# A change to a kernel

A Trainium2 kernel in raw Bass. Each change is traced through the code before it is run; then its result is given, and at the end why.

## The inputs

From the reference program:

~~~python
kernel_name = 'mk_decoder_postln_d4_seqx_r8_cb5e9e'
~~~

The reference program's inputs, by name, type and shape:

~~~text
x: float32 [32, 128, 128]
ctx_768: float32 [32, 77, 96]
mask_BxS_bf1: bool [32, 128]
mask_BxS2_bf1: bool [32, 77]
L0_attn_W_Q: float32 [32, 128, 32]
L0_attn_W_K: float32 [32, 128, 32]
L0_attn_W_V: float32 [256, 128, 1]
L0_attn_W_O: float32 [256, 1, 128]
L0_attn_b_Q: float32 [32, 32]
L0_attn_b_K: float32 [32, 32]
L0_attn_b_V: float32 [256, 1]
L0_attn_virtual_k: float32 [16, 32, 32]
L0_attn_virtual_v: float32 [16, 256, 1]
L0_xattn_Wq: float32 [128, 512]
L0_xattn_Wk: float32 [96, 512]
L0_xattn_Wv: float32 [96, 512]
L0_xattn_Wo: float32 [512, 128]
L0_xattn_bo: float32 [128]
L0_ffn_norm_scale: float32 [128]
L0_ffn_gate_w: float32 [128, 8]
L0_ffn_gate_b: float32 [8]
L0_ffn_mlp1_w: float32 [8, 128, 512]
L0_ffn_mlp1_b: float32 [8, 512]
L0_ffn_mlp2_w: float32 [8, 256, 128]
L0_ffn_mlp2_b: float32 [8, 128]
L1_attn_Wq: float32 [128, 128]
L1_attn_bq: float32 [128]
L1_attn_Wk: float32 [128, 128]
L1_attn_bk: float32 [128]
L1_attn_Wv: float32 [128, 128]
L1_attn_bv: float32 [128]
L1_attn_Wo: float32 [128, 128]
L1_attn_bo: float32 [128]
L1_xattn_w_q: float32 [128, 128]
L1_xattn_b_q: float32 [128]
L1_xattn_w_k: float32 [96, 128]
L1_xattn_b_k: float32 [128]
L1_xattn_w_v: float32 [96, 128]
L1_xattn_b_v: float32 [128]
L1_xattn_w_o: float32 [128, 128]
L1_xattn_b_o: float32 [128]
L1_ffn_router_w: float32 [128, 8]
L1_ffn_w1: float32 [8, 128, 128]
L1_ffn_w2: float32 [8, 128, 128]
L1_ffn_shared_gate_up: float32 [128, 256]
L1_ffn_shared_down: float32 [128, 128]
L1_ffn_shared_gate_w: float32 [128, 1]
L2_attn_Wq: float32 [128, 1024]
L2_attn_Wk: float32 [128, 1024]
L2_attn_Wv: float32 [128, 1024]
L2_attn_Wg: float32 [128, 1024]
L2_attn_bg: float32 [1024]
L2_attn_Wo: float32 [1024, 128]
L2_attn_ln1_w: float32 [128]
L2_attn_ln1_b: float32 [128]
L2_attn_ln2_w: float32 [128]
L2_attn_ln2_b: float32 [128]
L2_attn_W1: float32 [128, 512]
L2_attn_b1: float32 [512]
L2_attn_W2: float32 [512, 128]
L2_attn_b2: float32 [128]
L2_xattn_Wq: float32 [128, 128]
L2_xattn_Wk: float32 [96, 128]
L2_xattn_Wv: float32 [96, 128]
L2_xattn_W_film_in: float32 [128, 256]
L2_xattn_b_film_in: float32 [256]
L2_xattn_W_film_out: float32 [128, 256]
L2_xattn_b_film_out: float32 [256]
L2_xattn_g_norm_in: float32 [128]
L2_xattn_b_norm_in: float32 [128]
L2_xattn_g_norm_out: float32 [128]
L2_xattn_b_norm_out: float32 [128]
L2_xattn_g_ffn: float32 [128]
L2_xattn_b_ffn: float32 [128]
L2_xattn_W1: float32 [128, 512]
L2_xattn_b1: float32 [512]
L2_xattn_W2: float32 [512, 128]
L2_xattn_b2: float32 [128]
L2_xattn_log_dt: float32 [128]
L2_xattn_A_re: float32 [128, 64]
L2_xattn_A_im: float32 [128, 64]
L2_xattn_C_re: float32 [128, 64]
L2_xattn_C_im: float32 [128, 64]
L2_xattn_D_skip: float32 [128]
L2_xattn_mod_gate: float32 []
L2_ffn_Wg: float32 [128, 8]
L2_ffn_W1: float32 [8, 128, 512]
L2_ffn_b1: float32 [8, 512]
L2_ffn_W2: float32 [8, 512, 128]
L2_ffn_b2: float32 [8, 128]
L3_attn_Wq: float32 [128, 128]
L3_attn_bq: float32 [128]
L3_attn_Wk: float32 [128, 128]
L3_attn_bk: float32 [128]
L3_attn_Wv: float32 [128, 128]
L3_attn_bv: float32 [128]
L3_xattn_Wq: float32 [128, 128]
L3_xattn_bq: float32 [128]
L3_xattn_Wk: float32 [128, 96]
L3_xattn_bk: float32 [128]
L3_xattn_Wv: float32 [128, 96]
L3_xattn_bv: float32 [128]
L3_xattn_Wo: float32 [128, 128]
L3_xattn_bo: float32 [128]
L3_ffn_scale: float32 [128]
L3_ffn_centroids: float32 [8, 128]
L3_ffn_up_w: float32 [8, 128, 512]
L3_ffn_down_w: float32 [8, 256, 128]
~~~

## The kernel

This version passes the check below. Parts that the changes do not touch are left out, as marked.

~~~python
import math
from collections import namedtuple
from contextlib import ExitStack, contextmanager
import concourse.bass as bass
from concourse import mybir
ACT = mybir.ActivationFunctionType
ALU = mybir.AluOpType
AXX = mybir.AxisListType.X
F32 = mybir.dt.float32
U8 = mybir.dt.uint8
BF16 = mybir.dt.bfloat16
B_ALL = 32
P = 128
NB = 8
GB = 4
NG = NB // GB
GT = GB * P
L = 77
# ... lines 19 to 39 left out
def bc(ap, shape):
    return ap.broadcast_to(shape)
def pe_transpose4(nc, tiles, bank, ident):
    for j, t in enumerate(tiles):
        ins = nc.tensor.transpose(bank[:, j * P:(j + 1) * P], t, ident)
    return ins
def dve_ln_stats(nc, dve, E, s, k, src):
    st, mv = E.ln_stats[k % 8], E.ln_mv[k % 8]
    for b in range(GB):
        ins = nc.vector.bn_stats(st[:, b, :], src[:, b, :])
    ins.then_inc(s.ln_stats, 1)
    dve.wait_ge(s.ln_stats, k + 1)
    for b in range(GB):
        ins = nc.vector.bn_aggr(mv[:, b, :], st[:, b, :])
    ins.then_inc(s.ln_var, 1)
def dve_ln_apply(nc, dve, E, s, k, src, dst, scale=None, shift=None):
    mv, rstd = E.ln_mv[k % 8], E.ln_rstd[k % 8]
    dve.wait_ge(s.ln_std, k + 1)
    nc.vector.reciprocal(rstd[:], E.ln_std[k % 8][:]).then_inc(s.ln_rstd, 1)
    dve.wait_ge(s.ln_rstd, k + 1)
    for b in range(GB):
        ins = nc.vector.tensor_scalar(dst[:, b, :], src[:, b, :], mv[:, b, 0:1], rstd[:, b:b + 1],
                                      ALU.subtract, ALU.mult)
    if scale is not None:
        ins.then_inc(s.ln_core, 1)
        dve.wait_ge(s.ln_core, 2 * k + 1)
        ins = nc.vector.tensor_tensor(dst, dst, bc(scale.unsqueeze(1), [P, GB, P]), ALU.mult)
        ins.then_inc(s.ln_core, 1)
        dve.wait_ge(s.ln_core, 2 * k + 2)
        ins = nc.vector.tensor_tensor(dst, dst, bc(shift.unsqueeze(1), [P, GB, P]), ALU.add)
    return ins
def dve_layernorm(nc, dve, E, s, k, src, dst, scale=None, shift=None):
# ... lines 72 to 75 left out
def act_layernorm(nc, act, E, s, k):
    act.wait_ge(s.ln_var, k + 1)
    nc.scalar.activation(E.ln_std[k % 8][:], E.ln_mv[k % 8][:, :, 1], ACT.Sqrt,
                         bias=E.eps5[:]).then_inc(s.ln_std, 1)
# ... lines 80 to 85 left out
    mv, rstd = E.ln_mv[k % 8], E.ln_rstd[k % 8]
    dve.wait_ge(s.ln_rstd, k + 1)
    for b in range(GB):
        ins = nc.vector.tensor_scalar(dst[:, b, :], src[:, b, :], mv[:, b, 0:1], rstd[:, b:b + 1], ALU.subtract, ALU.mult)
# ... lines 90 to 97 left out
EXP_LN = "natural_log_exp_and_others"
LN = " ln_stats ln_var ln_std ln_rstd ln_core"
def grp(x, g):
    return x[:, g * GB:(g + 1) * GB, :]
def alloc_common(nc, ctx, E):
    def t(n, s, d=F32):
        return ctx.enter_context(nc.sbuf_tensor(n, s, d))
    E.x_all = t("x_res", [P, B_ALL, P]); E.ctx_all = t("ctx_T", [DC, B_ALL, L])
    E.vmask_all = t("vmask8", [P, B_ALL, L], U8); E.tmask_all = t("tmask8", [P, B_ALL], U8)
    E.act_warm = t("act_warm", [P, 1])
    E.ln_stats = [t(f"ln_stats{i}", [P, GB, 6]) for i in range(8)]
    E.ln_mv = [t(f"ln_mv{i}", [P, GB, 2]) for i in range(8)]
    E.ln_std = [t(f"ln_std{i}", [P, GB]) for i in range(8)]
    E.ln_rstd = [t(f"ln_rstd{i}", [P, GB]) for i in range(8)]
    E.ps = ctx.enter_context(nc.psum_tensor("banks", [P, 8, 512], F32))
    def scratch(c):
        return lambda n, s: c.enter_context(nc.sbuf_tensor(f"{n}_{nc.next_id()}", s, F32))
    E.scratch = scratch
def l0_attn(nc, E):
    W, PS = E.w, E.ps
    NB = B_ALL
    H, D, DV, VK = 32, 32, 8, 16
    K = P + VK
# ... lines 121 to 125 left out
    PB = 2
    NP = NB // PB
    PTOK = PB * P
# ... lines 129 to 132 left out
    FIRST = ["X", "K0", "Q0", "V", "K1", "Q1", "K2", "Q2", "K3", "Q3"]
    def due(n):
        return [(item, n // NPR + 1) for item in TAKE[n % NPR]] if n // NPR + 1 < NP else []
    with sublayer(nc, "cst vkc one xt_ps xt kq_ps raw flip0 flip1 cosm sinm rot v_ps v s_ps mx sub ex pt_ps pt z_ps shuf lnz rz zt o_ps res" + LN) as (s, ctx):
        sb = E.scratch(ctx)
        XT = sb("XT", [P, 2, PTOK])
        QT = sb("QT", [P, 2, NJ, PTOK]); KT = sb("KT", [P, 2, NJ, PB, K])
# ... lines 140 to 147 left out
        order = [(item, 0) for item in FIRST]
# ... lines 149 to 177 left out
        with nc.Block() as block:
# ... lines 179 to 279 left out
            def _(act):
                nc.scalar.preload_act_table_set(EXP_LN)
                def take(item, p):
                    if item == "V":
                        return
                    bank = ring(item, p)
                    if item == "X":
                        act.wait_ge(s.xt_ps, p + 1)
                        if p >= 2:
                            act.wait_ge(s.kq_ps, 8 * (p - 1))
                            act.wait_ge(s.v_ps, p - 1)
                        nc.scalar.copy(XT[:, p % 2, :], bank[:, 0:PTOK]).then_inc(s.xt, 1)
                        return
                    r, a = int(item[1]), int(item[0] == "Q")
                    q = NR * p + r
                    act.wait_ge(s.kq_ps, 2 * q + a + 1)
                    if q >= 2:
                        act.wait_ge(flips[q % 2], 128 * (q // 2))
                        act.wait_ge(s.cosm, 2 * (q - 1))
                    bias = W.bq if a else W.bk
                    for jj in range(2):
                        ins = nc.scalar.activation(RAW[:, q % 2, a, jj, :], bank[:, jj * PTOK:(jj + 1) * PTOK], ACT.Identity,
                                                   bias=bias[:, 2 * r + jj:2 * r + jj + 1])
                    ins.then_inc(s.raw, 1)
# ... lines 304 to 355 left out
            def _(dve):
# ... lines 357 to 367 left out
                def turn(q):
                    dve.wait_ge(flips[q % 2], 128 * (q // 2 + 1))
                    f = FL[:, q % 2].rearrange("p a j (b q) -> p (a j b) q", b=PB)
                    nc.vector.tensor_tensor(f, f, bc(E.sin.unsqueeze(1), [P, 8, P]), ALU.mult).then_inc(s.sinm, 1)
# ... lines 372 to 423 left out
def l0_xattn(nc, E, prefetch=()):
    W, PS = E.w, E.ps
# ... lines 426 to 431 left out
    with sublayer(nc, "xt_ps xt u_ps ua ud vz pz rb s_ps mx sub ex sm rz nm pt_ps pt zt_ps zt o_ps res w_ld" + LN) as (s, ctx):
        sb = E.scratch(ctx)
        QT = sb("QT", [P, NJ, NB * P]); KT = sb("KT", [P, NJ, NB, 2, L]); VA = sb("VA", [P, NB, H * D])
# ... lines 435 to 447 left out
        def done(eng, u):
# ... lines 449 to 602 left out
def moe(nc, E, kind, prefetch=(), store=None):
    W, PS = E.w, E.ps
    NB = B_ALL
    NG = NB // GB
    rms = kind in ("swiglu", "gated")
    NE = 8
# ... lines 609 to 641 stand in the diff
        m2 = sb("m2", [P, 2, PB]); ms = sb("ms", [P, 2, PB]); rstd = sb("rr", [P, 2, PB]); std = sb("sd", [P, 2, PB])
        RST = sb("RST", [P, 2, PB, 6]); RMV = sb("RMV", [P, 2, PB, 2])
        LG = sb("LG", [P, PB, 16]); M8 = sb("M8", [P, PB, 8]); RP = sb("RP", [P, PB, 16])
        XS = sb("XS", [P, PB, NE]); EX = sb("EX", [P, PB, NE]); SEL = sb("SEL", [P, PB, NE]); SX = sb("SX", [P, PB, NE])
        DEN = sb("DEN", [P, PB]); WT = sb("WT", [P, NB, NL]); WTT = sb("WTT", [NE, 2, GT])
        GATE = sb("GATE", [P, PB]) if shared else None; GL = sb("GL", [P, PB]) if shared else None
# ... lines 648 to 653 stand in the diff
            return PS[:, 6 + place[item] % 2, :]
        def side_free(pe, item):
            k = place[item] - 2
# ... lines 657 to 667 left out
            else:
                pe.wait_ge(s.accb, n + 1)
        with nc.Block() as block:
            @block.tensor
            def _(pe):
# ... lines 673 to 679 stand in the diff
                def logits(gp):
                    pe.wait_ge(s.xt, 2 * gp + 2)
                    side_free(pe, f"L{gp}")
                    for i in range(PB):
                        t = gp * PB + i
                        ins = nc.tensor.matmul(side(f"L{gp}")[:, i * NL:(i + 1) * NL], XT[:, t * P:(t + 1) * P], W.gw, start=True, stop=True)
                    ins.then_inc(s.lg_ps, 1)
                    if kind == "gated" and gp == 0:
                        pe.wait_ge(s.cn, 1)
                        side_free(pe, "C0")
                        nc.tensor.matmul(side("C0")[:, 0:NE], HALF[:], CN[:], start=True, stop=True).then_inc(s.cn_ps, 1)
                def up(u):
# ... lines 692 to 695 left out
                    for j in range(nblk[u]):
                        q = first[u] + j
                        if q >= 4:
                            p = q - 4
                            pu = max(i for i in range(U) if first[i] <= p)
# ... lines 701 to 705 left out
                            elif kind == "gated":
                                if pj % 2 == 0:
                                    pe.wait_ge(s.act_done, p // 2 + 1)
                                else:
                                    pe.wait_ge(s.dve_h, p // 2 + 1)
                            elif units[pu][0] < NE:
                                pe.wait_ge(s.act_done, pu + 1)
# ... lines 713 to 719 stand in the diff
                            w = W.w1[:, e, :]
                        elif kind == "gelu":
                            w = W.w1[:, e, j * P:(j + 1) * P]
                        elif kind == "swiglu":
                            w = W.w1[:, e, j % 2, (j // 2) * P:(j // 2 + 1) * P]
# ... lines 725 to 728 left out
                def down(u):
                    e, g = units[u]
                    if kind == "swiglu":
                        pe.wait_ge(s.gl2, 2 * u + 2)
                    elif kind == "gated":
                        pe.wait_ge(s.dve_h, 2 * u + 2)
                    elif kind == "gelu":
                        pe.wait_ge(s.act_done, 4 * u + 4)
                    elif e < NE:
                        pe.wait_ge(s.act_done, u + 1)
# ... lines 739 to 745 stand in the diff
                        w2 = [W.w2[:, e, j, :] for j in range(hb)]
                    for b in range(GB):
                        for j in range(len(w2)):
                            ins = nc.tensor.matmul(PS[:, 4 + u % 2, b * P:(b + 1) * P],
                                                   HT[:, u % 2, j, b * P:(b + 1) * P], w2[j],
                                                   start=j == 0, stop=j == len(w2) - 1)
                    ins.then_inc(s.y_ps, 1)
                def spread_weights(gp):
                    pe.wait_ge(s.wt, gp + 1)
                    for g in (2 * gp, 2 * gp + 1):
                        side_free(pe, f"W{g}")
                        for b in range(GB):
                            ins = nc.tensor.transpose(side(f"W{g}")[0:NE, b * P:(b + 1) * P], WT[:, g * GB + b, :], E.ident)
                        ins.then_inc(s.wtT_ps, 1)
                def bias(gp):
                    for g in (2 * gp, 2 * gp + 1):
                        pe.wait_ge(s.wtT, g + 1)
                        side_free(pe, f"B{g}")
                        for b in range(GB):
                            ins = nc.tensor.matmul(side(f"B{g}")[:, b * P:(b + 1) * P], WTT[:, g % 2, b * P:(b + 1) * P], W.b2, start=True, stop=True)
                        ins.then_inc(s.b2_ps, 1)
                turn(0)
                logits(0)
                up(0)
# ... lines 770 to 785 stand in the diff
                    sp.dma_start(dst, part).then_inc(s.w_ld, 16)
                if prefetch:
# ... lines 788 to 794 stand in the diff
            def _(act):
                def root(gp):
                    act.wait_ge(s.rm_ms, gp + 1)
# ... lines 798 to 815 stand in the diff
                        act.wait_ge(s.y_ps, u - 1)
                    if kind == "gelu":
                        for j in range(4):
                            act.wait_ge(s.h_ps, first[u] + j + 1)
                            ins = nc.scalar.activation(HT[:, u % 2, j, :], PS[:, (first[u] + j) % 4, :], ACT.Gelu,
                                                       bias=W.b1[:, e, j:j + 1]).then_inc(s.act_done, 1)
# ... lines 822 to 829 left out
                    elif kind == "gated":
                        for j in range(2):
                            k = 2 * u + j
                            act.wait_ge(s.h_ps, first[u] + 2 * j + 1)
                            if k >= 2:
                                act.wait_ge(s.dve_h, k - 1)
                            nc.scalar.activation(T1[:, k % 2, :], PS[:, (first[u] + 2 * j) % 4, :], ACT.Silu).then_inc(s.act_done, 1)
                    else:
                        for j in range(2):
                            k = 2 * u + j
                            act.wait_ge(s.glu, k + 1)
# ... lines 841 to 888 stand in the diff
                    dve.wait_ge(s.rm_var, gp + 1)
# ... lines 890 to 906 stand in the diff
                        nc.vector.tensor_tensor(LG[:, :, 0:NE], logits, bc(W.gb.unsqueeze(1), [P, PB, NE]), ALU.add).then_inc(s.lg, 1)
                    elif kind == "gated":
                        if gp == 0:
                            dve.wait_ge(s.cn_ps, 1)
                            nc.vector.tensor_copy(CNR[:], side("C0")[:, 0:NE]).then_inc(s.cn_row, 1)
                            dve.wait_ge(s.cn_row, 1)
                        nc.vector.tensor_tensor(LG[:, :, 0:NE], logits, bc(CNR[:].unsqueeze(1), [P, PB, NE]), ALU.add).then_inc(s.lg, 1)
                    else:
                        if shared:
                            nc.vector.tensor_copy(GL[:], logits[:, :, NE])
                        nc.vector.tensor_copy(LG[:, :, 0:NE], logits[:, :, 0:NE]).then_inc(s.lg, 1)
                    dve.wait_ge(s.lg, gp + 1)
                    for i in range(PB):
                        ins = nc.vector.max(M8[:, i, :], LG[:, i, 0:NE])
                    ins.then_inc(s.m8, 1)
# ... lines 922 to 927 stand in the diff
                        ins = nc.vector.match_replace(RP[:, i, :], M8[:, i, :], LG[:, i, :], 2 * NEG)
                    ins.then_inc(s.rep, 1)
                    dve.wait_ge(s.rep, gp + 1)
                    if kind == "gated":
# ... lines 932 to 948 stand in the diff
                        dve.wait_ge(s.y_ps, u - 1)
                    if kind == "gated":
                        for j in range(2):
                            k = 2 * u + j
                            dve.wait_ge(s.h_ps, first[u] + 2 * j + 2)
                            dve.wait_ge(s.act_done, k + 1)
# ... lines 955 to 980 left out
                def combine(u):
                    e, g = units[u]
                    dve.wait_ge(s.y_ps, u + 1)
                    if e == 0:
                        dve.wait_ge(s.wt, g // 2 + 1)
                        if double:
                            dve.wait_ge(s.two, g // 2 + 1)
                    for b in range(GB):
                        t = g * GB + b
                        ins = nc.vector.scalar_tensor_tensor(R[:, t, :], PS[:, 4 + u % 2, b * P:(b + 1) * P], WT[:, t, e:e + 1],
                                                             R[:, t, :], ALU.mult, ALU.add)
                    ins.then_inc(s.acc, 1)
                def add_bias(gp):
                    for g in (2 * gp, 2 * gp + 1):
                        dve.wait_ge(s.b2_ps, g + 1)
                        nc.vector.tensor_tensor(grp(R, g), grp(R, g), side(f"B{g}").rearrange("p (b d) -> p b d", b=GB), ALU.add).then_inc(s.accb, 1)
                def weight_rows(gp):
                    for g in (2 * gp, 2 * gp + 1):
                        dve.wait_ge(s.wtT_ps, g + 1)
                        nc.vector.tensor_copy(WTT[:, g % 2, :], side(f"W{g}")[0:NE, :]).then_inc(s.wtT, 1)
                nc.vector.memset(LG[:, :, NE:16], NEG)
                if kind == "gated":
                    nc.vector.memset(HALF[:], -0.5)
                    nc.vector.tensor_tensor(CN[:], W.gw, W.gw, ALU.mult).then_inc(s.cn, 1)
                if kind == "swiglu":
                    nc.vector.tensor_copy(b1p[:], W.b1[:, :, 0, :])
# ... lines 1007 to 1051 stand in the diff
def l3_ffn(nc, E, **kw): moe(nc, E, "gated", **kw)
def l1_attn(nc, E):
    W, PS = E.w, E.ps
    H, D = 16, 8
    with sublayer(nc, "xt_ps xt qk_ps v_ps neg pos ex q v kv_ps kvm ks kvd n_ps den rz zn zt_ps zt o_ps rb res" + LN) as (s, ctx):
        sb = E.scratch(ctx)
        NEGP = sb("NEG", [P, 2 * NG, GT]); Q = sb("Q", [P, 2 * NG, GT])
        V = sb("V", [P, NB, P + 1])
# ... lines 1060 to 1179 left out
def xattn16(nc, E, prefetch=()):
    W, PS = E.w, E.ps
    NB = B_ALL
    NG = NB // GB
# ... lines 1184 to 1188 left out
    with sublayer(nc, "xt_ps xt k_ps k kd v_ps v one q_ps q s_ps mx sub ex pt_ps pt z_ps rz zt o_ps rb res w_ld" + LN) as (s, ctx):
        sb = E.scratch(ctx)
        XT = sb("XT", [P, 2, GT]); QT = sb("QT", [P, 2, GT]); KT = sb("KT", [P, 2, GB, L]); KD = sb("KD", [P, 2, GB, 4, L])
# ... lines 1192 to 1196 left out
        order = [("X", 0), ("K", 0), ("V", 0), ("Q", 0)]
# ... lines 1198 to 1255 left out
                        ins = nc.tensor.transpose(bank_of("T", k)[0:L, c * P:(c + 1) * P], SM[:, t % 3, 4 * c + a, :], E.ident)
# ... lines 1257 to 1405 left out
    W, PS = E.w, E.ps
    NG = B_ALL // GB
# ... lines 1408 to 1424 left out
        sb = E.scratch(ctx)
# ... lines 1426 to 1728 left out
def ffn(nc, E, post_norm=False, coming=()):
    W, PS = E.w, E.ps
    NH = 4
    with sublayer(nc, "xn xt_ps xt h_ps hid y_ps xr res po pr c_ld" + LN) as (s, ctx):
        sb = E.scratch(ctx)
# ... lines 1734 to 1800 left out
def l2_tail(nc, E, A, M, u_dram, fo_dram):
    PS = E.ps
    NG = B_ALL // GB
# ... lines 1804 to 1808 left out
    units = []
# ... lines 1810 to 1819 left out
    with sublayer(nc, "st_a var_a ln_a rs_a nm_a xn st_o var_o ln_o rs_o nm_o ex_ st_i var_i ln_i rs_i nm_i xi "
                      "prep mb tm tx xt hid h_ps y_ps rx0 rx res te xe k_ps k v_ps v q_ps q s_ps sc m8 wk sub ex nx den rden wh aw a_ps at "
                      "c_ps ct f_ps fc fb u1 u2 aff su0 su1 sf0 sf1") as (s, ctx):
        sb = E.scratch(ctx)
# ... lines 1824 to 1830 left out
        U = sb("U", [P, 2, GB, P]); F = sb("F", [P, 2, GB, 4 * P])
# ... lines 1832 to 1837 left out
        R = E.r_all
# ... lines 1839 to 1861 left out
        with nc.Block() as block:
# ... lines 1863 to 1924 left out
                def turn(g):
                    o = begin("TX", g)
                    pe.wait_ge(s.xn, g + 1)
                    pe_transpose4(nc, [XN[:, b, :] for b in range(GB)], o, E.ident).then_inc(s.tx, 1)
# ... lines 1929 to 1950 left out
                def root(kind, g):
                    c, _, var, lnv, rs, _ = ln[kind]
                    act.wait_ge(var, g + 1)
                    nc.scalar.activation(LV[:, c, g % 2], MV[:, c, g % 2, :, 1], ACT.Ln, bias=E.eps5[:]).then_inc(lnv, 1)
                    act.wait_ge(lnv, g + 1)
                    nc.scalar.activation(RS[:, c, g % 2], LV[:, c, g % 2], ACT.Exp, scale=-0.5).then_inc(rs, 1)
# ... lines 1957 to 2068 left out
            def _(dve):
                def stats(kind, g, src):
                    c, st, var, _, _, nm = ln[kind]
# ... lines 2072 to 2096 left out
                def weigh(g):
                    o = g % 2
                    dve.wait_ge(s.ex, g + 1)
                    nc.vector.scalar_tensor_tensor(EX[:, o], WK[:], GONE, EX[:, o], ALU.is_equal, ALU.mult).then_inc(s.nx, 1)
                    dve.wait_ge(s.nx, g + 1)
                    nc.vector.tensor_reduce(DEN[:, o], EX[:, o], AXX, ALU.add).then_inc(s.den, 1)
                    dve.wait_ge(s.den, g + 1)
                    nc.vector.reciprocal(DEN[:, o], DEN[:, o]).then_inc(s.rden, 1)
                    dve.wait_ge(s.rden, g + 1)
                    if g >= 2:
                        dve.wait_ge(s.aw, g - 1)
                    nc.vector.tensor_tensor(WH[:, o], DEN[:, o], bc(TM[:, g * GB:(g + 1) * GB].unsqueeze(1), [P, H, GB]), ALU.mult).then_inc(s.wh, 1)
# ... lines 2109 to 2151 left out
def s4d_kernel(nc, E, k_dram, prefetch=()):
    W = E.w
# ... lines 2154 to 2157 left out
        sb = E.scratch(ctx)
# ... lines 2159 to 2276 left out
def s4d_conv(nc, E, k_dram, u_dram, y_dram, prefetch):
    PS = E.ps
    DCH = 16
    NCH = P // DCH
    with sublayer(nc, "u_ld t_ld0 t_ld1 ur_ps ur y_ps y y_st w_ld") as (s, ctx):
        sb = E.scratch(ctx)
        U = sb("U", [P, B_ALL, P]); Y = sb("Y", [P, B_ALL, P]); T = sb("T", [P, 2, DCH, P]); UR = sb("UR", [P, B_ALL, P])
# ... lines 2284 to 2321 left out
def l2_xattn_out(nc, E, half, coming=()):
# ... lines 2323 to 2331 left out
    ffn(nc, E, post_norm=True, coming=coming)
def l3_attn(nc, E):
    W = E.w
    PS = E.ps
    with sublayer(nc, "xt_ps xt qk_ps qk v_ps v s_ps mx sub ex pt_ps pt z_ps rz zn res" + LN) as (s, ctx):
        sb = E.scratch(ctx)
        QT = sb("QT", [P, 2, GT]); KT = sb("KT", [P, 2, GT]); VA = sb("VA", [P, 2, GB, P + 1])
# ... lines 2339 to 2437 left out
        E = Environment()
        E.weights = {}
# ... lines 2440 to 2482 left out
        E.ident, E.ones_row, E.eps5, E.eps6, E.one = c["ident"], c["ones_row"], c["eps5"], c["eps6"], c["one"]
        E.ln2_20, E.headmask, E.flip, E.mask4 = c["ln2_20"], c["headmask"], c["flip"], c["mask4"]
        c, later = consts(top, "a_")
        E.blockmask = c["blockmask"]
        E.gla_sum, E.gla_after, E.gla_upto, E.gla_tril = c["gla_sum"], c["gla_after"], c["gla_upto"], c["gla_tril"]
# ... lines 2488 to 2533 left out
        E.r_all = region[:, RESID:RESID + B_ALL * P].rearrange("p (b d) -> p b d", b=B_ALL)
# ... lines 2535 to 2547 left out
def layout(i):
    import numpy as np
    col = lambda v: v.reshape(-1, 1)
    row = lambda v: v.reshape(1, -1)
    rep = lambda v: np.broadcast_to(v.reshape(1, -1), (P, v.size))
    split = lambda w: w.reshape(w.shape[0] // P, P, w.shape[1]).transpose(1, 0, 2)
    esplit = lambda w: w.reshape(w.shape[0], w.shape[1] // P, P, w.shape[2]).transpose(2, 0, 1, 3)
    d = {}
    def put(layer, **arrays):
        for k, a in arrays.items():
            d[f"{layer}__{k}"] = a
# ... lines 2559 to 2572 left out
    wo[:, :, 0] = g("W_O")[:, 0, :][perm].reshape(4, 8, 8, P)
    put("l0_attn", **l0, wv=g("W_V")[:, :, 0].T[:, perm], bv=rep(g("b_V").reshape(-1)[perm]), wo=wo.reshape(4, P, P).transpose(1, 0, 2),
        vk=vk.reshape(P, 8, 16), vv=vv.reshape(P, 4, P))
# ... lines 2576 to 2582 stand in the diff
    put("l1_attn", wq=g("Wq").T, wk=g("Wk").T, wv=g("Wv").T, wo=g("Wo").T, bq=col(g("bq")), bk=row(g("bk")), bv=rep(g("bv")), bo=rep(g("bo")))
    g = lambda n: i["L1_xattn_" + n]
    put("l1_xattn", wq=g("w_q"), wk=g("w_k"), wv=g("w_v"), wo=g("w_o"), bq=col(g("b_q")), bk=col(g("b_k")), bv=rep(g("b_v")), bo=rep(g("b_o")))
    g = lambda n: i["L1_ffn_" + n]
    put("l1_ffn", gw=np.concatenate([g("router_w"), g("shared_gate_w")], 1), w1=g("w1").transpose(1, 0, 2), w2=g("w2").transpose(1, 0, 2),
# ... lines 2588 to 2601 left out
    put("l2_ffn", gw=g("Wg"), w1=g("W1").transpose(1, 0, 2), b1=g("b1").reshape(8, 4, P).transpose(2, 0, 1), w2=esplit(g("W2")), b2=g("b2"))
    g = lambda n: i["L3_attn_" + n]
    put("l3_attn", wq=g("Wq").T, wk=g("Wk").T, wv=g("Wv").T, bq=col(g("bq")), bk=col(g("bk")), bv=rep(g("bv")))
# ... lines 2605 to 2611 stand in the diff
    d["tmask"] = i["mask_BxS_bf1"].view(np.uint8).T
    return {k: np.ascontiguousarray(a) for k, a in d.items()} | shape_constants()
def shape_constants():
# ... lines 2615 to 2651 left out
~~~

## The check

Each version is built for the chip and then run in the instruction-level simulator with its race detector on. The run must end, and the outputs must be finite and agree with the reference within bounds. A version can fail by a data race, a semaphore race, a deadlock, NaN or inf, wrong values, a read of memory that it has not written, or a refusal by the build. The simulator fills memory that was never written with NaN and refuses most reads of bytes that still belong to an earlier tile.

## Change 1, to the kernel above

~~~diff
--- before.py
+++ after.py
@@ -609,33 +609,37 @@
     blocks = {"swiglu": 4, "silu": 1, "gelu": 4, "gated": 4}[kind]
     hb = {"swiglu": 2, "silu": 1, "gelu": 4, "gated": 2}[kind]
     shared = kind == "silu"
-    units = [(e, g) for e in range(NE) for g in range(NG)]
-    if shared:
-        units += [(NE, g) for g in range(NG)]
-    U = len(units)
     NL = NE + 1 if shared else NE
     NPAIR = NG // 2
+    S = 2 * NL
+    units = [(e, 2 * gp + i) for gp in range(NPAIR) for e in range(NL) for i in range(2)]
+    U = len(units)
     PB = 2 * GB
     nblk = [2 if (shared and e == NE) else blocks for e, g in units]
     first = [sum(nblk[:u]) for u in range(U)]
     eps = {"swiglu": E.eps5, "gated": E.eps6}.get(kind)
     double = kind in ("swiglu", "gated")
     has_b2 = kind in ("swiglu", "gelu")
+    spill = kind == "swiglu"
     R = E.x
+    def slot(u):
+        gp, k = divmod(u, S)
+        return k, gp - 1 if gp else None, gp if gp < NPAIR else None, gp + 1 if gp + 1 < NPAIR else None
     order = ["T0", "T1", "L0"] + (["C0"] if kind == "gated" else [])
-    for u in range(1, 2 * NPAIR + 2):
-        if u % 2 == 1 and u // 2 + 1 < NPAIR:
-            order += [f"T{u + 1}", f"T{u + 2}"]
-        if has_b2 and u % 2 == 1 and u >= 3:
-            order += [f"B{u - 3}", f"B{u - 2}"]
-        if u % 2 == 1 and u // 2 + 1 < NPAIR:
-            order += [f"L{u // 2 + 1}"]
-        if has_b2 and u % 2 == 0:
-            order += [f"W{u - 2}", f"W{u - 1}"]
+    for u in range(1, U):
+        k, _, here, coming = slot(u)
+        if has_b2 and k == 5:
+            order += [f"W{2 * here}", f"W{2 * here + 1}"]
+        if has_b2 and k == 7:
+            order += [f"B{2 * here}", f"B{2 * here + 1}"]
+        if k == 8 and coming is not None:
+            order += [f"T{2 * coming}", f"T{2 * coming + 1}"]
+        if k == 10 and coming is not None:
+            order += [f"L{coming}"]
     place = {item: k for k, item in enumerate(order)}
     with sublayer(nc, "rm_stats rm_var rm_m2 rm_ms rm_std rm_rstd tn two xt_ps xt cn cn_ps cn_row lg_ps lg lgz m8 m8m rep sel sub ex "
                       "selx den rden wt wt_ps wtT_ps wtT b2_ps accb b1 "
-                      "xo w_ld st h_ps act_done dve_h glu sig gs gl2 y_ps acc" + LN) as (s, ctx):
+                      "xo xo2 w_ld st h_ps act_done dve_h glu sig gs gl2 y_ps yw acc badd f_st rm_var2 f_var f_ln f_rs f_nm gate1 gate2") as (s, ctx):
         sb = E.scratch(ctx)
         XT = sb("XT", [P, NB * P])
         TN = sb("TN", [P, 2, PB, P]) if rms else None
@@ -648,6 +652,9 @@
         HT = sb("HT", [P, 2, hb, GT])
         T1 = sb("T1", [P, 2, GT]); T2 = sb("T2", [P, 2, GT]); T3 = sb("T3", [P, 2, GT])
         CN = sb("CN", [P, NE]); CNR = sb("CNR", [P, NE]); HALF = sb("HALF", [P, P]) if kind == "gated" else None
+        FST = sb("FST", [P, PB, 6]); FMV = sb("FMV", [P, PB, 2]); FLV = sb("FLV", [P, PB]); FRS = sb("FRS", [P, PB]); FNM = sb("FNM", [P, PB])
+        T4 = sb("T4", [P, 2, GT]) if spill else None
+        BB = sb("BB", [P, 2, GT]) if spill else None
         b1p = sb("b1p", [P, NE, 2]) if kind == "swiglu" else None
         b1lin = sb("b1l", [P, NE, 2]) if kind == "swiglu" else None
         def side(item):
@@ -673,7 +680,7 @@
                 def turn(gp):
                     for g in (2 * gp, 2 * gp + 1):
                         if rms:
-                            pe.wait_ge(s.tn, gp + 1)
+                            pe.wait_ge(s.tn, g + 1)
                         side_free(pe, f"T{g}")
                         src = [TN[:, gp % 2, (g % 2) * GB + b, :] for b in range(GB)] if rms else [E.x[:, g * GB + b, :] for b in range(GB)]
                         pe_transpose4(nc, src, side(f"T{g}"), E.ident).then_inc(s.xt_ps, 1)
@@ -713,7 +720,7 @@
                             elif pj == 0:
                                 pe.wait_ge(s.act_done, pu + 1)
                             else:
-                                pe.wait_ge(s.dve_h, pu - NE * NG + 1)
+                                pe.wait_ge(s.dve_h, units[pu][1] + 1)
                         if shared and e == NE:
                             w = W.sgu[:, j * P:(j + 1) * P]
                         elif kind == "silu":
@@ -739,7 +746,7 @@
                     else:
                         pe.wait_ge(s.dve_h, g + 1)
                     if u >= 2:
-                        pe.wait_ge(s.acc, u - 1)
+                        pe.wait_ge(s.yw if spill else s.acc, u - 1)
                     if kind == "silu":
                         w2 = [W.sd[:] if e == NE else W.w2[:, e, :]]
                     else:
@@ -770,16 +777,16 @@
                 for u in range(1, U + 1):
                     if u < U:
                         up(u)
-                    ahead = u // 2 + 1
-                    if u % 2 == 1 and ahead < NPAIR:
-                        turn(ahead)
-                    if has_b2 and u % 2 == 1 and 3 <= u <= 2 * NPAIR + 1:
-                        bias((u - 3) // 2)
+                    k, _, here, coming = slot(u)
+                    if has_b2 and k == 5:
+                        spread_weights(here)
+                    if has_b2 and k == 7:
+                        bias(here)
+                    if k == 8 and coming is not None:
+                        turn(coming)
                     down(u - 1)
-                    if u % 2 == 1 and ahead < NPAIR:
-                        logits(ahead)
-                    if has_b2 and u % 2 == 0 and u <= 2 * NPAIR:
-                        spread_weights(u // 2 - 1)
+                    if k == 10 and coming is not None:
+                        logits(coming)
             @block.sync
             def _(sp):
                 for dst, part in prefetch:
@@ -788,7 +795,10 @@
                     sp.wait_ge(s.w_ld, 16 * len(prefetch))
                 if store is not None:
                     for g in range(NG):
-                        sp.wait_ge(s.xo, g + 1)
+                        if g < NG - 1:
+                            sp.wait_ge(s.xo, g + 1)
+                        else:
+                            sp.wait_ge(s.xo2, 1)
                         sp.dma_start(store[:, g * GB:(g + 1) * GB], grp(E.x, g)).then_inc(s.st, 16)
                     sp.wait_ge(s.st, 16 * NG)
             @block.scalar
@@ -798,18 +808,61 @@
                     nc.scalar.activation(std[:, gp % 2], ms[:, gp % 2], ACT.Ln, bias=eps[:]).then_inc(s.rm_std, 1)
                     act.wait_ge(s.rm_std, gp + 1)
                     nc.scalar.activation(rstd[:, gp % 2], std[:, gp % 2], ACT.Exp, scale=-0.5).then_inc(s.rm_rstd, 1)
+                def scale_rows(g):
+                    o = (g // 2) % 2
+                    act.wait_ge(s.rm_rstd, g // 2 + 1)
+                    if g >= 4:
+                        act.wait_ge(s.xt_ps, g - 3)
+                    for b in range(GB):
+                        i = (g % 2) * GB + b
+                        ins = nc.scalar.activation(TN[:, o, i, :], E.x[:, g * GB + b, :], ACT.Identity, scale=rstd[:, o, i:i + 1])
+                    ins.then_inc(s.tn, 1)
                 def take(gp):
                     for g in (2 * gp, 2 * gp + 1):
                         act.wait_ge(s.xt_ps, g + 1)
-                        nc.scalar.copy(XT[:, g * GT:(g + 1) * GT], side(f"T{g}")).then_inc(s.xt, 1)
+                        if rms:
+                            nc.scalar.activation(XT[:, g * GT:(g + 1) * GT], side(f"T{g}"), ACT.Identity, scale=W.scale).then_inc(s.xt, 1)
+                        else:
+                            nc.scalar.copy(XT[:, g * GT:(g + 1) * GT], side(f"T{g}")).then_inc(s.xt, 1)
                 def soften(gp):
                     act.wait_ge(s.sub, gp + 1)
                     nc.scalar.activation(EX[:], XS[:], ACT.Exp).then_inc(s.ex, 1)
                     if shared:
-                        nc.scalar.activation(GATE[:], GL[:], ACT.Sigmoid).then_inc(s.ex, 1)
+                        nc.scalar.activation(GATE[:], GL[:], ACT.Exp, scale=-1.0).then_inc(s.ex, 1)
+                def final_root(gp):
+                    act.wait_ge(s.f_var, gp + 1)
+                    nc.scalar.activation(FLV[:], FMV[:, :, 1], ACT.Ln, bias=E.eps5[:]).then_inc(s.f_ln, 1)
+                    act.wait_ge(s.f_ln, gp + 1)
+                    nc.scalar.activation(FRS[:], FLV[:], ACT.Exp, scale=-0.5).then_inc(s.f_rs, 1)
+                def final_apply(g):
+                    act.wait_ge(s.f_nm, g // 2 + 1)
+                    for b in range(GB):
+                        i = (g % 2) * GB + b
+                        x = E.x[:, g * GB + b, :]
+                        ins = nc.scalar.activation(x, x, ACT.Identity, bias=FNM[:, i:i + 1], scale=FRS[:, i:i + 1])
+                    ins.then_inc(s.xo, 1)
+                def weigh(u):
+                    e, g = units[u]
+                    act.wait_ge(s.y_ps, u + 1)
+                    if e == 0:
+                        act.wait_ge(s.wt, g // 2 + 1)
+                    if u >= 2:
+                        act.wait_ge(s.acc, u - 1)
+                    for b in range(GB):
+                        ins = nc.scalar.activation(T4[:, u % 2, b * P:(b + 1) * P], PS[:, 4 + u % 2, b * P:(b + 1) * P], ACT.Identity,
+                                                   scale=WT[:, g * GB + b, e:e + 1])
+                    ins.then_inc(s.yw, 1)
+                def save_bias(gp):
+                    for g in (2 * gp, 2 * gp + 1):
+                        act.wait_ge(s.b2_ps, g + 1)
+                        if g >= 2:
+                            act.wait_ge(s.badd, g - 1)
+                        nc.scalar.copy(BB[:, g % 2, :], side(f"B{g}")).then_inc(s.accb, 1)
+                nc.scalar.preload_act_table_set(EXP_LN)
                 if rms:
-                    nc.scalar.preload_act_table_set(EXP_LN)
                     root(0)
+                    for g in range(2):
+                        scale_rows(g)
                 take(0)
                 for u, (e, g) in enumerate(units):
                     if u >= 2 and kind in ("gelu", "silu"):
@@ -841,48 +894,91 @@
                             if k >= 2:
                                 act.wait_ge(s.gs, k - 1)
                             nc.scalar.activation(T2[:, k % 2, :], T1[:, k % 2, :], ACT.Sigmoid, scale=1.702).then_inc(s.sig, 1)
-                    if u % 2 == 0 and u // 2 < NPAIR:
-                        if kind != "silu" and (kind != "gated" or u // 2 + 1 < NPAIR):
-                            nc.scalar.preload_act_table_set(EXP_LN)
-                        if kind != "gated":
-                            soften(u // 2)
-                        if rms and u // 2 + 1 < NPAIR:
-                            root(u // 2 + 1)
-                    if u % 2 == 0 and u // 2 + 1 < NPAIR:
-                        take(u // 2 + 1)
-                    last = u - (U - NG)
-                    if last == NG // 2 + 1:
-                        for n in range(NG // 2):
-                            act_layernorm(nc, act, E, s, n)
-                for n in range(NG // 2, NG):
-                    act_layernorm(nc, act, E, s, n)
+                    if spill and u:
+                        weigh(u - 1)
+                    k, done, here, coming = slot(u)
+                    if u == 0 and kind != "gated":
+                        nc.scalar.preload_act_table_set(EXP_LN)
+                        soften(0)
+                    if k == 5:
+                        nc.scalar.preload_act_table_set(EXP_LN)
+                        if rms and coming is not None:
+                            root(coming)
+                            scale_rows(2 * coming)
+                        if done is not None:
+                            final_root(done)
+                    if k == 6 and rms and coming is not None:
+                        scale_rows(2 * coming + 1)
+                    if k == 8 and spill:
+                        save_bias(here)
+                    if k == 9 and coming is not None:
+                        take(coming)
+                    if k in (10, 11) and done is not None:
+                        final_apply(2 * done + k - 10)
+                    if k == 12 and kind != "gated" and coming is not None:
+                        nc.scalar.preload_act_table_set(EXP_LN)
+                        soften(coming)
+                if spill:
+                    weigh(U - 1)
+                nc.scalar.preload_act_table_set(EXP_LN)
+                final_root(NPAIR - 1)
+                final_apply(NG - 2)
             @block.gpsimd
             def _(pool):
                 def twice(gp):
-                    pool.wait_ge(s.tn, gp + 1)
+                    pool.wait_ge(s.tn, 2 * gp + 2)
                     x = E.x[:, gp * PB:(gp + 1) * PB, :]
                     nc.gpsimd.tensor_tensor(x, x, x, ALU.add).then_inc(s.two, 1)
+                def centre(gp):
+                    pool.wait_ge(s.f_rs, gp + 1)
+                    nc.gpsimd.tensor_tensor(FNM[:], FNM[:], FRS[:], ALU.mult).then_inc(s.f_nm, 1)
+                def add_rows(u):
+                    e, g = units[u]
+                    pool.wait_ge(s.yw, u + 1)
+                    if e == 0:
+                        pool.wait_ge(s.two, g // 2 + 1)
+                    elif u >= 2:
+                        pool.wait_ge(s.acc, u - 1)
+                    if has_b2 and u % S in (10, 11):
+                        pool.wait_ge(s.badd, g + 1)
+                    x = grp(R, g)
+                    nc.gpsimd.tensor_tensor(x, x, T4[:, u % 2, :].rearrange("p (b d) -> p b d", b=GB), ALU.add).then_inc(s.acc, 1)
+                def add_saved(gp):
+                    for g in (2 * gp, 2 * gp + 1):
+                        pool.wait_ge(s.accb, g + 1)
+                        x = grp(R, g)
+                        nc.gpsimd.tensor_tensor(x, x, BB[:, g % 2, :].rearrange("p (b d) -> p b d", b=GB), ALU.add).then_inc(s.badd, 1)
                 if double:
                     twice(0)
-                if kind == "swiglu":
-                    for u, (e, g) in enumerate(units):
+                for u in range(U):
+                    k, done, here, coming = slot(u)
+                    if spill:
                         for j in range(2):
-                            k = 2 * u + j
-                            pool.wait_ge(s.sig, k + 1)
-                            nc.gpsimd.tensor_tensor(T1[:, k % 2, :], T1[:, k % 2, :], T2[:, k % 2, :], ALU.mult).then_inc(s.gs, 1)
-                        if u % 2 == 0 and u // 2 + 1 < NPAIR:
-                            twice(u // 2 + 1)
-                elif double:
-                    for gp in range(1, NPAIR):
-                        twice(gp)
+                            q = 2 * u + j
+                            pool.wait_ge(s.sig, q + 1)
+                            nc.gpsimd.tensor_tensor(T1[:, q % 2, :], T1[:, q % 2, :], T2[:, q % 2, :], ALU.mult).then_inc(s.gs, 1)
+                        if u:
+                            add_rows(u - 1)
+                    if k == 6 and done is not None:
+                        centre(done)
+                    if k == 9 and spill:
+                        pool.wait_ge(s.acc, u)
+                        add_saved(here)
+                    if k == 10 and double and coming is not None:
+                        twice(coming)
+                if spill:
+                    add_rows(U - 1)
+                centre(NPAIR - 1)
             @block.vector
             def _(dve):
-                def rms_norm(gp):
+                def rms_stats(gp, half):
                     o = gp % 2
-                    for i in range(PB):
+                    for i in range(half * GB, half * GB + GB):
                         ins = nc.vector.bn_stats(RST[:, o, i, :], E.x[:, gp * PB + i, :])
                     ins.then_inc(s.rm_stats, 1)
-                    dve.wait_ge(s.rm_stats, gp + 1)
+                def rms_sum(gp):
+                    o = gp % 2
+                    dve.wait_ge(s.rm_stats, 2 * gp + 2)
                     for i in range(PB):
                         ins = nc.vector.bn_aggr(RMV[:, o, i, :], RST[:, o, i, :])
                     ins.then_inc(s.rm_var, 1)
@@ -890,17 +986,25 @@
                     nc.vector.tensor_tensor(m2[:, o], RMV[:, o, :, 0], RMV[:, o, :, 0], ALU.mult).then_inc(s.rm_m2, 1)
                     dve.wait_ge(s.rm_m2, gp + 1)
                     nc.vector.tensor_tensor(ms[:, o], m2[:, o], RMV[:, o, :, 1], ALU.add).then_inc(s.rm_ms, 1)
-                def rms_apply(gp):
-                    o = gp % 2
-                    dve.wait_ge(s.rm_rstd, gp + 1)
-                    if gp >= 2:
-                        dve.wait_ge(s.xt_ps, 2 * gp - 2)
+                def final_stats(g):
+                    if spill:
+                        dve.wait_ge(s.acc, (g // 2 + 1) * S - 1 + g % 2)
+                        dve.wait_ge(s.badd, g + 1)
+                    if g % 2 == 0 and g:
+                        dve.wait_ge(s.f_rs, g // 2)
+                    for b in range(GB):
+                        ins = nc.vector.bn_stats(FST[:, (g % 2) * GB + b, :], R[:, g * GB + b, :])
+                    ins.then_inc(s.f_st, 1)
+                def final_sum(gp):
+                    dve.wait_ge(s.f_st, 2 * gp + 2)
+                    if gp:
+                        dve.wait_ge(s.xo, 2 * gp)
                     for i in range(PB):
-                        ins = nc.vector.scalar_tensor_tensor(TN[:, o, i, :], E.x[:, gp * PB + i, :], rstd[:, o, i:i + 1], W.scale,
-                                                             ALU.mult, ALU.mult)
-                    ins.then_inc(s.tn, 1)
-                def route(gp):
-                    wt = WT[:, gp * PB:(gp + 1) * PB, :]
+                        ins = nc.vector.bn_aggr(FMV[:, i, :], FST[:, i, :])
+                    ins.then_inc(s.rm_var2, 1)
+                    dve.wait_ge(s.rm_var2, gp + 1)
+                    nc.vector.tensor_scalar(FNM[:], FMV[:, :, 0], -1.0, None, ALU.mult).then_inc(s.f_var, 1)
+                def pick(gp):
                     dve.wait_ge(s.lg_ps, gp + 1)
                     logits = side(f"L{gp}")[:, 0:PB * NL].rearrange("p (t e) -> p t e", e=NL)
                     if kind == "swiglu":
@@ -922,6 +1026,8 @@
                     dve.wait_ge(s.m8, gp + 1)
                     if kind != "gated":
                         nc.vector.tensor_tensor(XS[:], LG[:, :, 0:NE], bc(M8[:, :, 0:1], [P, PB, NE]), ALU.subtract).then_inc(s.sub, 1)
+                def mark(gp):
+                    wt = WT[:, gp * PB:(gp + 1) * PB, :]
                     nc.vector.memset(M8[:, :, (1 if kind == "gated" else 2):8], NEG).then_inc(s.m8m, 1)
                     dve.wait_ge(s.m8m, gp + 1)
                     for i in range(PB):
@@ -932,17 +1038,26 @@
                         nc.vector.tensor_tensor(wt[:, :, 0:NE], RP[:, :, 0:NE], LG[:, :, 0:NE], ALU.not_equal).then_inc(s.wt, 1)
                     else:
                         nc.vector.tensor_tensor(SEL[:], RP[:, :, 0:NE], LG[:, :, 0:NE], ALU.not_equal).then_inc(s.sel, 1)
-                        dve.wait_ge(s.sel, gp + 1)
-                        dve.wait_ge(s.ex, (2 if shared else 1) * (gp + 1))
-                        nc.vector.tensor_tensor(SX[:], EX[:], SEL[:], ALU.mult).then_inc(s.selx, 1)
-                        dve.wait_ge(s.selx, gp + 1)
-                        nc.vector.tensor_reduce(DEN[:], SX[:] if kind == "swiglu" else EX[:], AXX, ALU.add).then_inc(s.den, 1)
-                        dve.wait_ge(s.den, gp + 1)
-                        nc.vector.reciprocal(DEN[:], DEN[:]).then_inc(s.rden, 1)
-                        dve.wait_ge(s.rden, gp + 1)
-                        if shared:
-                            nc.vector.tensor_copy(wt[:, :, NE], GATE[:])
-                        nc.vector.tensor_tensor(wt[:, :, 0:NE], SX[:], bc(DEN[:].unsqueeze(2), [P, PB, NE]), ALU.mult).then_inc(s.wt, 1)
+                def share(gp):
+                    wt = WT[:, gp * PB:(gp + 1) * PB, :]
+                    if kind == "gated":
+                        return
+                    dve.wait_ge(s.sel, gp + 1)
+                    dve.wait_ge(s.ex, (2 if shared else 1) * (gp + 1))
+                    nc.vector.tensor_tensor(SX[:], EX[:], SEL[:], ALU.mult).then_inc(s.selx, 1)
+                    if shared:
+                        nc.vector.tensor_scalar(GATE[:], GATE[:], 1.0, None, ALU.add).then_inc(s.gate1, 1)
+                    dve.wait_ge(s.selx, gp + 1)
+                    nc.vector.tensor_reduce(DEN[:], SX[:] if kind == "swiglu" else EX[:], AXX, ALU.add).then_inc(s.den, 1)
+                    if shared:
+                        dve.wait_ge(s.gate1, gp + 1)
+                        nc.vector.reciprocal(wt[:, :, NE], GATE[:]).then_inc(s.gate2, 1)
+                    dve.wait_ge(s.den, gp + 1)
+                    nc.vector.reciprocal(DEN[:], DEN[:]).then_inc(s.rden, 1)
+                    dve.wait_ge(s.rden, gp + 1)
+                    if shared:
+                        dve.wait_ge(s.gate2, gp + 1)
+                    nc.vector.tensor_tensor(wt[:, :, 0:NE], SX[:], bc(DEN[:].unsqueeze(2), [P, PB, NE]), ALU.mult).then_inc(s.wt, 1)
                 def hidden(u):
                     e, g = units[u]
                     if u >= 2 and kind in ("gated", "swiglu"):
@@ -1007,45 +1122,57 @@
                     nc.vector.tensor_scalar(b1lin[:], W.b1[:, :, 1, :], 1.0, None, ALU.add).then_inc(s.b1, 1)
                     dve.wait_ge(s.b1, 1)
                 if rms:
-                    rms_norm(0)
-                    rms_apply(0)
+                    for half in range(2):
+                        rms_stats(0, half)
+                    rms_sum(0)
                 hidden(0)
-                if kind == "swiglu":
+                if spill:
                     gate(0)
-                if rms:
-                    rms_norm(1)
-                route(0)
-                if rms:
-                    rms_apply(1)
+                pick(0)
+                mark(0)
+                share(0)
                 for u in range(1, U + 1):
                     if u < U:
                         hidden(u)
-                    if u >= 2:
-                        dve.wait_ge(s.acc, u - 1)
-                    combine(u - 1)
-                    if kind == "swiglu" and u < U:
+                    if not spill:
+                        if u >= 3:
+                            dve.wait_ge(s.acc, u - 2)
+                        combine(u - 1)
+                    k, done, here, coming = slot(u)
+                    if rms and coming is not None and k in (1, 2):
+                        rms_stats(coming, k - 1)
+                    if rms and coming is not None and k == 3:
+                        rms_sum(coming)
+                    if done is not None and here is not None and k in (2, 3):
+                        if not spill:
+                            dve.wait_ge(s.acc, done * S + S)
+                        final_stats(2 * done + k - 2)
+                    if done is not None and here is not None and k == 4:
+                        final_sum(done)
+                    if has_b2 and k == 6:
+                        weight_rows(here)
+                    if has_b2 and not spill and k == 9:
+                        dve.wait_ge(s.acc, u)
+                        add_bias(here)
+                        dve.wait_ge(s.accb, 2 * here + 2)
+                    if coming is not None and k == 11:
+                        pick(coming)
+                    if coming is not None and k == 12:
+                        mark(coming)
+                    if coming is not None and k == 13:
+                        share(coming)
+                    if spill and u < U:
                         gate(u)
-                    if u % 2 == 0 and u // 2 < NPAIR:
-                        if rms and u // 2 + 1 < NPAIR:
-                            rms_norm(u // 2 + 1)
-                        route(u // 2)
-                        if rms and u // 2 + 1 < NPAIR:
-                            rms_apply(u // 2 + 1)
-                    if has_b2 and u % 2 == 0 and u <= 2 * NPAIR:
-                        weight_rows(u // 2 - 1)
-                    if has_b2 and u % 2 == 1 and 3 <= u <= 2 * NPAIR + 1:
-                        dve.wait_ge(s.acc, u)
-                        add_bias((u - 3) // 2)
-                        dve.wait_ge(s.accb, u - 1)
-                    last = u - 1 - (U - NG)
-                    if last >= 0:
-                        dve.wait_ge(s.acc, u)
-                        dve_ln_stats(nc, dve, E, s, last, grp(R, last))
-                    if last >= NG // 2 + 1 and last < NG - 1 + 1:
-                        n = last - NG // 2 - 1
-                        dve_ln_apply(nc, dve, E, s, n, grp(R, n), grp(E.x, n)).then_inc(s.xo, 1)
-                for n in range(NG // 2 - 1, NG):
-                    dve_ln_apply(nc, dve, E, s, n, grp(R, n), grp(E.x, n)).then_inc(s.xo, 1)
+                if not spill:
+                    dve.wait_ge(s.acc, U)
+                for g in (NG - 2, NG - 1):
+                    final_stats(g)
+                final_sum(NPAIR - 1)
+                dve.wait_ge(s.f_rs, NPAIR)
+                for b in range(GB):
+                    x = E.x[:, (NG - 1) * GB + b, :]
+                    ins = nc.vector.tensor_scalar(x, x, FMV[:, GB + b, 0:1], FRS[:, GB + b:GB + b + 1], ALU.subtract, ALU.mult)
+                ins.then_inc(s.xo2, 1)
 def l0_ffn(nc, E, **kw): moe(nc, E, "swiglu", **kw)
 def l1_ffn(nc, E, **kw): moe(nc, E, "silu", **kw)
 def l2_ffn(nc, E, **kw): moe(nc, E, "gelu", **kw)
@@ -2576,7 +2703,7 @@
     g = lambda n: i["L0_xattn_" + n]
     put("l0_xattn", wq=g("Wq"), wk=g("Wk"), wv=g("Wv"), wo=split(g("Wo")), bo=rep(g("bo")))
     g = lambda n: i["L0_ffn_" + n]
-    put("l0_ffn", scale=rep(g("norm_scale")), gw=g("gate_w"), gb=rep(g("gate_b")),
+    put("l0_ffn", scale=col(g("norm_scale")), gw=g("gate_w"), gb=rep(g("gate_b")),
         w1=g("mlp1_w").reshape(8, P, 256, 2).transpose(1, 0, 3, 2), b1=g("mlp1_b").reshape(8, 2, P, 2).transpose(2, 0, 3, 1),
         w2=esplit(g("mlp2_w")), b2=g("mlp2_b"))
     g = lambda n: i["L1_attn_" + n]
@@ -2605,7 +2732,7 @@
     g = lambda n: i["L3_xattn_" + n]
     put("l3_xattn", wq=g("Wq").T, wk=g("Wk").T, wv=g("Wv").T, wo=g("Wo").T, bq=col(g("bq")), bk=col(g("bk")), bv=rep(g("bv")), bo=rep(g("bo")))
     g = lambda n: i["L3_ffn_" + n]
-    put("l3_ffn", scale=rep(g("scale")), gw=g("centroids").T, w1=g("up_w").transpose(1, 0, 2), w2=esplit(g("down_w")))
+    put("l3_ffn", scale=col(g("scale")), gw=g("centroids").T, w1=g("up_w").transpose(1, 0, 2), w2=esplit(g("down_w")))
     d["x"] = i["x"].transpose(1, 0, 2)
     d["ctxT"] = i["ctx_768"].transpose(2, 0, 1)
     d["vmask"] = np.broadcast_to(i["mask_BxS2_bf1"].view(np.uint8)[None], (P, B_ALL, L))
~~~

### Trace

1. Hunks in order.
- Units: pair-major `units`, `S = 2 * NL`, `spill`, `slot`, a new side-bank `order`, and a new semaphore list.
- Scratch: FST, FMV, FLV, FRS, FNM, and for swiglu T4 and BB.
- PE: `turn` waits `tn` per group; the shared unit's `dve_h` count; `down` waits `yw` under `spill`; the loop calls spread/bias/turn/down/logits by k.
- SP: the last store waits `xo2`.
- ACT: `scale_rows`, scaled `take`, `final_root`, `final_apply`, `weigh`, `save_bias`, and a new loop tail.
- Pool: `centre`, `add_rows`, `add_saved`, and a rescheduled `twice`.
- DVE: split rms and route, final statistics, and a new loop.
- Layout: `scale` becomes a column.

2. Constants. In `moe`, `NB = B_ALL` = 32 and GB = 4, so NG = 8, NPAIR = 4 and PB = 8. Swiglu and gelu have NL = 8, S = 16, U = 64; silu has NL = 9, S = 18, U = 72. `slot(64)` for NL = 8 gives k = 0, done 3, here None, coming None, so no call at u = U takes a None pair. The first two units are (0,0) and (0,1), then (1,0), (1,1), up to (7,1), then (0,2).

3. Do rms and TN start correctly in swiglu? DVE runs `rms_stats(0, 0)`, `rms_stats(0, 1)` (rm_stats 2), and `rms_sum(0)` waits `2 * gp + 2` = 2. ACT `root(0)` raises rm_rstd to 1, and `scale_rows(0)` and `scale_rows(1)` raise tn to 2. PE `turn(0)` waits tn 1, then 2. At the middle trip g = 4, TN slot 0 rows 0..3 are rewritten after `act.wait_ge(s.xt_ps, g - 3)` = 1, which is the transpose of g = 0. That closes. `twice(0)` doubles E.x only after tn 2, so both the statistics and the ACT reads precede it.

4. Are `scale=W.scale` and `col(g("norm_scale"))` consistent? XT has the feature on the partition after the transpose, and a column is one value per partition, which is what an ACTIVATE scale operand takes. The old row use inside `rms_apply` is removed along with the layout. Closed.

5. T4 and the y banks. `weigh(u)` waits y_ps u + 1, writes T4[u%2], and for u >= 2 waits acc u - 1, which is `add_rows(u-2)`. `down(u)` rewrites bank 4 + u%2 after yw u - 1, which is `weigh(u-2)`. `add_rows(2)` touches g = 0 again after acc 1, so Pool's write-then-read of R is waited for, as the Trainium skill's GPSIMD page requires where another core wrote the bytes. For e == 0 both `wt` (ACT) and `two` (Pool) are waited on. The Pool operands are in SBUF, so PSUM is not touched from there. Closed.

6. Side banks. `place` for swiglu: T0 0, T1 1, L0 2 (no C0). At u = 5, k = 5: W0 3, W1 4. At u = 7: B0 5, B1 6. At u = 8: T2 7, T3 8. At u = 10: L1 9. The PE call order is spread_weights at 5, bias at 7, turn at 8 and logits at 10, the same as the list.

7. What does each item wait for? `side_free` starts `k = place[item] - 2`, so it waits for the reader of the item two earlier in the bank pair. Its middle branches are left out; the last is `else: pe.wait_ge(s.accb, n + 1)`, the count raised by whoever drains a B item.
- W0 follows T1, drained by `take(0)`; W1 follows L0, drained by `pick(0)`.
- B0 follows W0, and B1 follows W1, drained by `weight_rows(0)` on DVE at k = 6, before PE's u = 7 needs it.
- T2 at place 7 follows B0 at place 5, so it needs accb 1.

8. Who raises accb in swiglu? `add_bias` on DVE is called only under `has_b2 and not spill`. The only other increment is `save_bias`: `nc.scalar.copy(BB[:, g % 2, :], side(f"B{g}")).then_inc(s.accb, 1)`. It is called on ACT at `if k == 8 and spill: save_bias(here)`, that is, in the ACT trip u = 8.

9. Can ACT reach that call while PE stands at T2? The ACT trip u = 8 is: the sigmoids of unit 8, then `if spill and u: weigh(u - 1)`, then the k tests. `weigh(7)` begins `act.wait_ge(s.y_ps, u + 1)` = y_ps 8. Each `down` raises y_ps once, on its last matmul, so 8 means `down(7)`. On PE the trip u = 8 runs

`up(8)`; `if k == 8 and coming is not None: turn(coming)`; `down(u - 1)`.

`turn(1)` stands before `down(7)`, and coming is 1 there. So PE waits in `side_free("T2")` for accb 1, ACT must pass `weigh(7)` before it issues `save_bias(0)`, and `weigh(7)` needs `down(7)`, which is behind `turn(1)` on PE.

10. Does some other order break the cycle? Each engine has one instruction stream with in-order waits, so ACT cannot pass its y_ps wait and PE cannot pass its accb wait. TensorE's pull-ahead concerns LDWEIGHTS only and not a later MATMUL. PE's increments stop at y_ps 7: down(0) to down(6) ran in trips 1 to 7. accb stays 0. The cycle does not depend on timing.

11. Could it fail before trip 8? In swiglu, trip 1: `weigh(0)` needs wt 1; `share(0)` needs ex 1 from `soften(0)` in ACT's trip 0, before that weigh; `soften(0)` needs `sub` from `pick(0)`, which follows `gate(0)`. This closes. Trip 5: `root(1)` needs rm_ms 2, from `rms_sum(1)` at DVE trip 3. Trips 5 and 6 give tn 3 and 4, both before PE's `turn(1)`. `weight_rows(0)` at DVE trip 6 needs wtT_ps from PE trip 5. No stall is met earlier.

12. The other kinds, briefly. In gelu accb comes from `add_bias` on DVE at k = 9, called after `combine(8)`, itself needing y_ps 9. T2 at PE trip 8 also waits accb 1 before `down(7)`, while DVE at trip 8 runs `combine(7)` needing y_ps 8: the same kind of cycle. Silu and gated have no B items, so T2 follows an L or T item there.

13. Other spots. The shared unit's `dve_h` count, `units[pu][1] + 1`, matches shared units met in order g = 0, 1, 2. `final_root(done)` at k = 5 follows `final_sum(done)` at DVE k = 4; `centre` at k = 6 precedes `final_apply` at k = 10. Of the new scratch, T4 and BB take 4096 bytes per partition each; the SBUF total cannot be formed from the printed lines.

14. Forecast. The fault is in the first MoE layer, swiglu, at trip 8: PE waits at `turn(1)` for accb 1, while ACT waits in `weigh(7)` for y_ps 8, held up behind that same `turn(1)`. It holds on every schedule, and no race or bad read was found ahead of it. The left-out middle of `side_free` is the only unseen piece, and its printed last branch is the accb wait. The version should hang.

Verdict before the run: it deadlocks (chance of passing: 4 in 100).

### Result

The version deadlocked.

~~~text
DeadlockException: Deadlock detected!
simulate(): machine quiescent with 13 timeline(s) still parked — deadlock:
  Core 0: PE waits for ACT, ACT waits for PE.
  Core 0: PE is stuck at I-13982 (Matmult, kernel.py:44): accb_13738 (Sem147) is 0 and must be >= 1. ACT I-15273 (TensorCopy, kernel.py:860) would add 1, but comes 5 instructions after I-15267, where ACT is stuck; 7 more instructions would add to it.
  Core 0: ACT is stuck at I-15267 (EventSemaphore, just before kernel.py:852): y_ps_13751 (Sem134) is 7 and must be >= 8. PE I-14001 (Matmult, kernel.py:756) would add 1, but comes 17 instructions after I-13982, where PE is stuck; 56 more instructions would add to it.
  Core 0: SP is stuck at I-18009 (EventSemaphore): barrier_Pool_Activation_PE_DVE_SP_release (Sem97) is 0 and must be >= 1. PL I-18012 (EventSemaphore, just before kernel.py:36) would add 4, but comes 246 instructions after I-16136, where PL is stuck; 51 more instructions would add to it.
  Core 0: PL is stuck at I-16136 (EventSemaphore, just before kernel.py:945): yw_13752 (Sem133) is 7 and must be >= 8. ACT I-15271 (Activation, kernel.py:852) would add 1, but comes 4 instructions afte
~~~

## Trying a fix

Steps 9 and 12 found it: PE's accb 0 is `turn(1)`, ACT's y_ps 7 is `weigh(7)`. Gelu's `add_bias` also needs `down(8)`, so `turn` moves behind `down` at k = 9. Separately, `add_rows(9)` follows `add_saved(0)` on group 1 without a badd wait; 9 joins 10 and 11.

~~~diff
--- before.py
+++ after.py
@@ -783,7 +783,7 @@
                     if has_b2 and k == 7:
                         bias(here)
-                    if k == 8 and coming is not None:
+                    down(u - 1)
+                    if k == 9 and coming is not None:
                         turn(coming)
-                    down(u - 1)
                     if k == 10 and coming is not None:
                         logits(coming)
@@ -940,5 +940,5 @@
                     elif u >= 2:
                         pool.wait_ge(s.acc, u - 1)
-                    if has_b2 and u % S in (10, 11):
+                    if has_b2 and u % S in (9, 10, 11):
                         pool.wait_ge(s.badd, g + 1)
                     x = grp(R, g)
~~~

Swiglu now issues down(7) before waiting for accb, and gelu issues down(8), so each bias reader can finish. ACT's take at k = 9 still finds its transposes coming, and the side-bank order is unchanged. The Pool wait counts badd already issued on Pool, so it cannot block. The remaining risk is a race or a numerical fault in later layers that the early deadlock hid, including the left-out lines. Chance of passing: 77 in 100.

The patched version passed the check.

The run confirms that the patched order ends and agrees with the reference; it was not run on a chip. It cures the cycle. The transposes of the next pair are now asked for a trip later, behind `down(8)`, so some of the planned lead is given up. The `order` test still says `k == 8`, harmless since the places stay the same. The added 9 in the Pool guard was not tested alone.

## Why change 1 failed

The deciding rule is in the code: each engine meets its waits in stream order, so the drain of a bank must not need work that stands behind the bank's next user. The original kernel also called `turn` before `down`, but in swiglu and gelu its later T items followed T, L or W items, and L2, behind B0, was called after `down`. A chip would hang too: the Trainium skill's hang page lists unsatisfiable waits as a cause.

The trace in hindsight. The forecast was right, and steps 8 and 9 decided it.

Step 5 is false where it says "Pool's write-then-read of R is waited for": `add_rows(9)` is unit (4, 1), runs after `add_saved(0)` wrote group 1 (only the two T1 multiplies of unit 10 stand between), and waits only yw 10 and acc 8. Its guard `u % S in (10, 11)` omits 9, so badd 2 is not awaited. The patched version adds 9 to the guard. Whether the detector would object without it was not run. Both instructions cover the same 128 partitions, so no Q7 core reads there what another core wrote.

Step 7 inferred the wait from the printed last branch of `side_free`, its middle left out; the message settles it as accb 1. Step 12's gelu cycle follows from the code but was not reached in the failing run.

Step 14 is false where it calls the middle of `side_free` "the only unseen piece": lines of `up` and the body of `gate` are left out too, and step 11's "No stall is met earlier" rests on them. The counts in the message bear that step out up to y_ps 7.

To carry over. When a schedule or a bank order is rearranged, take each item that reuses a bank, find the instruction that drains the previous occupant, and check that nothing this drain needs stands behind the new item on the waiting engine. What it needs includes the waits that stand before it in its own engine's stream, as `weigh(7)` stands before `save_bias(0)`, and whatever those waits need in turn.
